# A change to a kernel

A Trainium2 kernel in raw Bass. Each change is traced through the code before it is run; then its result is given, and at the end why.

## The inputs

The reference program's inputs, by name, type and shape:

~~~text
L0_attn_x: float32 [4, 256, 256]
L0_attn_W_qkvz: float32 [12288, 256]
L0_attn_W_ba: float32 [64, 256]
L0_attn_conv_w: float32 [8192, 4]
L0_attn_dt_bias: float32 [32]
L0_attn_A_log: float32 [32]
L0_attn_norm_w: float32 [128]
L0_attn_W_out: float32 [256, 4096]
L0_ffn_sw1: float32 [2, 256, 176]
L0_ffn_sb1: float32 [2, 176]
L0_ffn_sw2: float32 [2, 176, 256]
L0_ffn_sb2: float32 [2, 256]
L0_ffn_rw1: float32 [32, 256, 176]
L0_ffn_rb1: float32 [32, 176]
L0_ffn_rw2: float32 [32, 176, 256]
L0_ffn_rb2: float32 [32, 256]
L0_ffn_router_w: float32 [256, 32]
L0_ffn_router_b: float32 [32]
~~~

## The kernel

This version passes the check below. Parts that the changes do not touch are left out, as marked.

~~~python
from contextlib import ExitStack
import numpy as np
import concourse.bass as bass
from concourse import mybir
F32 = mybir.dt.float32
F16 = mybir.dt.float16
U8 = mybir.dt.uint8
ALU = mybir.AluOpType
ACT = mybir.ActivationFunctionType
AX = mybir.AxisListType.X
P = 128
B, S, D = 4, 256, 256
# ... lines 13 to 16 left out
TOK = B * S
# ... lines 18 to 52 left out
TABLE = [
    ("y0", 1, 2, 2), ("ss", 0, 0, 2), ("acc", 0, 3, 3), ("end", 20, None, 3), ("g", 1, 2, 2), ("lo", 1, None, 1), ("y1", 1, 2, 2),
    ("ln", 0, 0, 2), ("n16", 0, 0, 1), ("weights", 1, None, 1), ("rr", 1, 2, 2), ("kk", 0, 1, 1), ("rex", 0, 0, 2),
    ("evict", 17, None, 1), ("y2", 1, 2, 2), ("ht", 0, 0, 2), ("kk", 1, 1, 1), ("eye", 1, 2, 1), ("fill", 0, None, 0), ("exp", 0, 1, 1),
    ("mask", 0, 1, 1), ("rest", 0, None, 0), ("nt", 0, 1, 1), ("cross", 0, 1, 1), ("cw", 0, None, 0), ("at", 0, 0, 1), ("o", 0, 1, 2),
    ("evict", 0, None, 0), ("n16", 0, 1, 1), ("at", 1, 0, 1), ("tap", 0, None, 0), ("vn", 1, 2, 2), ("w", 0, 0, 1), ("tap", 1, None, 0),
    ("sqr", 0, 1, 2), ("end", 32, None, 2), ("fill", 1, None, 0), ("hth", 0, 0, 2), ("t", 0, 0, 1), ("hsum", 0, 1, 2),
    ("rest", 1, None, 0), ("cap", 0, 2, 1), ("tap", 2, None, 0), ("x", 1, 0, 1), ("u", 0, 0, 1), ("xe", 1, 0, 1), ("fill", 2, None, 0),
    ("qx", 0, 0, 1), ("evict", 1, None, 0), ("hz", 0, 1, 2), ("w", 1, 0, 1), ("htl", 0, 0, 2), ("t", 1, 0, 1), ("rest", 2, None, 0),
    ("tap", 3, None, 0), ("at", 0, 1, 1), ("x", 2, 0, 1), ("ss", 0, 1, 2), ("xe", 2, 0, 1), ("u", 1, 0, 1), ("qx", 1, 0, 1),
    ("exb", 0, 1, 1), ("tap", 4, None, 0), ("w", 2, 0, 1), ("ln", 0, 1, 2), ("at", 1, 1, 1), ("row", 0, 2, 1), ("proj", 0, 0, 2),
    ("t", 2, 0, 1), ("nl", 0, 0, 1), ("rex", 0, 1, 2), ("tap", 5, None, 0), ("evict", 2, None, 0), ("kk", 0, 2, 1), ("u", 2, 0, 1),
    ("cap", 1, 2, 1), ("acc", 0, 0, 2), ("exp", 0, 2, 1), ("x", 3, 0, 1), ("ht", 0, 1, 2), ("kk", 1, 2, 1), ("fill", 3, None, 0),
    ("tap", 6, None, 0), ("hth", 0, 1, 2), ("xe", 3, 0, 1), ("rest", 3, None, 0), ("mask", 0, 2, 1), ("htl", 0, 1, 2),
    ("tap", 7, None, 0), ("w", 3, 0, 1), ("cross", 0, 2, 1), ("evict", 3, None, 0), ("o", 0, 2, 2), ("t", 3, 0, 1), ("nl", 0, 1, 1),
    ("cap", 0, 3, 1), ("tap", 8, None, 0), ("cap", 1, 3, 1), ("u", 3, 0, 1), ("x", 4, 0, 1), ("sqr", 0, 2, 2), ("proj", 0, 1, 2),
    ("nt", 0, 2, 1), ("xe", 4, 0, 1), ("hsum", 0, 2, 2), ("hz", 0, 2, 2), ("exb", 0, 2, 1), ("n16", 0, 2, 1), ("w", 4, 0, 1),
    ("tap", 9, None, 0), ("exp", 0, 3, 1), ("fill", 4, None, 0), ("qx", 0, 1, 1), ("t", 4, 0, 1), ("rest", 4, None, 0), ("nl", 0, 2, 1),
    ("tap", 10, None, 0), ("x", 5, 0, 1), ("ss", 0, 2, 2), ("u", 4, 0, 1), ("xe", 5, 0, 1), ("at", 0, 2, 1), ("evict", 4, None, 0),
    ("tap", 11, None, 0), ("w", 5, 0, 1), ("qx", 1, 1, 1), ("ln", 0, 2, 2), ("t", 5, 0, 1), ("fill", 5, None, 0), ("wo", 1, None, 1),
    ("tap", 12, None, 0), ("exb", 0, 3, 1), ("rest", 5, None, 0), ("rex", 0, 2, 2), ("end", 33, None, 2), ("row", 0, 0, 0),
    ("at", 1, 2, 1), ("row", 0, 3, 1), ("acc", 0, 1, 2), ("x", 6, 0, 1), ("kk", 0, 3, 1), ("wo", 2, None, 1), ("xe", 6, 0, 1),
    ("tap", 13, None, 0), ("evict", 5, None, 0), ("u", 5, 0, 1), ("kk", 1, 3, 1), ("qx", 0, 2, 1), ("owts", 0, None, 0),
    ("tap", 14, None, 0), ("mask", 0, 3, 1), ("fill", 6, None, 0), ("silu", 0, None, 0), ("tap", 15, None, 0), ("w", 6, 0, 1),
    ("at", 0, 3, 1), ("rest", 6, None, 0), ("u", 6, 0, 1), ("cross", 0, 3, 1), ("tap", 16, None, 0), ("y0", 0, 0, 1), ("o", 0, 3, 2),
    ("end", 34, None, 2), ("g", 0, 0, 1), ("sc", 0, None, 0), ("tap", 17, None, 0), ("evict", 6, None, 0), ("wo", 0, None, 0),
    ("nt", 0, 3, 1), ("y1", 0, 0, 1), ("tap", 18, None, 0), ("n16", 0, 3, 1), ("fill", 7, None, 0), ("sqr", 0, 3, 2), ("end", 0, None, 2),
    ("rr", 0, 0, 1), ("at", 1, 3, 1), ("silu", 1, None, 0), ("tap", 19, None, 0), ("w", 0, 2, 1), ("y2", 0, 0, 1), ("t", 0, 2, 1),
    ("rest", 7, None, 0), ("vn", 0, 0, 1), ("tap", 20, None, 0), ("x", 1, 2, 1), ("evict", 7, None, 0), ("v0s", 0, 0, 1), ("u", 0, 2, 1),
    ("fill", 8, None, 0), ("xe", 1, 2, 1), ("tap", 21, None, 0), ("cap", 0, 0, 0), ("w", 1, 2, 1), ("hsum", 0, 3, 2), ("end", 1, None, 2),
    ("end", 2, None, 2), ("silu", 2, None, 0), ("t", 1, 2, 1), ("p", 0, 0, 1), ("tap", 22, None, 0), ("eye", 0, 0, 0), ("cap", 1, 0, 0),
    ("x", 2, 2, 1), ("rest", 8, None, 0), ("u", 1, 2, 1), ("xe", 2, 2, 1), ("tap", 23, None, 0), ("sq", 0, None, 0), ("cap", 0, 1, 0),
    ("w", 2, 2, 1), ("hz", 0, 3, 2), ("end", 3, None, 2), ("end", 4, None, 2), ("fill", 9, None, 0), ("t", 2, 2, 1),
    ("evict", 8, None, 0), ("rest", 9, None, 0), ("silu", 3, None, 0), ("ht", 0, 2, 2), ("x", 3, 2, 1), ("fill", 10, None, 0),
    ("u", 2, 2, 1), ("xe", 3, 2, 1), ("rest", 10, None, 0), ("r1h", 0, 0, 1), ("evict", 9, None, 0), ("w", 3, 2, 1), ("hth", 0, 2, 2),
    ("end", 35, None, 2), ("t", 3, 2, 1), ("fill", 11, None, 0), ("evict", 10, None, 0), ("htl", 0, 2, 2), ("end", 36, None, 2),
    ("u", 3, 2, 1), ("y0", 1, 0, 1), ("cap", 1, 1, 0), ("x", 4, 2, 1), ("rest", 11, None, 0), ("xe", 4, 2, 1), ("qx", 1, 2, 1),
    ("fill", 14, None, 0), ("g", 1, 0, 1), ("w", 4, 2, 1), ("nl", 0, 3, 1), ("evict", 11, None, 0), ("t", 4, 2, 1), ("y1", 1, 0, 1),
    ("hi", 0, None, 0), ("u", 4, 2, 1), ("qx", 0, 3, 1), ("evict", 14, None, 0), ("x", 5, 2, 1), ("fill", 12, None, 0), ("rr", 1, 0, 1),
    ("xe", 5, 2, 1), ("lo", 0, None, 0), ("y2", 1, 0, 1), ("w", 5, 2, 1), ("eye", 1, 0, 0), ("t", 5, 2, 1), ("ss", 0, 3, 2),
    ("u", 5, 2, 1), ("evict", 12, None, 0), ("x", 6, 2, 1), ("fill", 13, None, 0), ("xe", 6, 2, 1), ("vn", 1, 0, 1), ("w", 6, 2, 1),
    ("fill", 15, None, 0), ("evict", 13, None, 0), ("u", 6, 2, 1), ("eye", 0, 2, 0), ("nexp", 0, None, 0), ("y0", 0, 2, 1),
    ("proj", 0, 2, 2), ("end", 40, None, 1), ("qx", 1, 3, 1), ("g", 0, 2, 1), ("nmul", 0, None, 0), ("qsq", 0, None, 0), ("ln", 0, 3, 2),
    ("end", 5, None, 2), ("end", 6, None, 2), ("end", 7, None, 2), ("end", 8, None, 2), ("y1", 0, 2, 1), ("exb", 0, 0, 0),
    ("evict", 15, None, 0), ("acc", 0, 2, 2), ("row", 0, 1, 0), ("kk", 0, 0, 0), ("exp", 0, 0, 0), ("rr", 0, 2, 1), ("kk", 1, 0, 0),
    ("rex", 0, 3, 2), ("end", 9, None, 2), ("y2", 0, 2, 1), ("mask", 0, 0, 0), ("fill", 16, None, 0), ("vn", 0, 2, 1),
    ("end", 30, None, 1), ("fill", 17, None, 0), ("ht", 0, 3, 2), ("cross", 0, 0, 0), ("v0s", 0, 2, 1), ("o", 0, 0, 1), ("hth", 0, 3, 2),
    ("evict", 16, None, 0), ("htl", 0, 3, 2), ("end", 10, None, 2), ("p", 0, 2, 1), ("sqr", 0, 0, 1), ("hi", 1, None, 0), ("hz", 0, 0, 1),
    ("hsum", 0, 0, 1), ("proj", 0, 3, 2), ("end", 11, None, 2), ("end", 12, None, 2), ("end", 37, None, 2), ("end", 38, None, 2),
    ("r1h", 0, 2, 1), ("end", 31, None, 1), ("nt", 0, 0, 0),
# ... lines 103 to 105 left out
def sequence():
    for n in range(-4, HQK + 4):
        for what, k, b, lag in TABLE:
# ... lines 109 to 113 left out
            if what == "end" and g != HQK - 1:
                continue
            if (-1 if what == "weights" else 0) <= g < HQK:
                yield what, k, (None, g)
            if g == 0 and what == "tap" and k % 3 == 2 and k // 3 < GATES:
                yield "gate", k // 3, (None, 0)
def shape_constants():
# ... lines 121 to 128 left out
    eye16 = np.broadcast_to(np.eye(P, dtype=np.float16)[:, None], (P, 5, P)).copy()
    eye16[:, 4] *= -1
# ... lines 131 to 136 left out
    return c32, eye16, lev
def build(nc, x, wqkvz, wba, convw, dtb, alog, normw, wout, wm, b1, b2, rw, rb, c32, eye16, lev, gsc, rowsc, out):
    ctx = ExitStack()
    with ctx:
        def sb(name, shape, dt=F32):
            return ctx.enter_context(nc.sbuf_tensor(name, shape, dt))
        def sem(name):
            return ctx.enter_context(nc.semaphore(name))
# ... lines 145 to 155 left out
        eye = sb("eye", [P, 5, P], F16)
# ... lines 157 to 172 left out
        wo = sb("wo", [P, 2, D])
        wohl = sb("wohl", [P, 2, 2, 2, D], F16)
        cw = sb("cw", [P, 2, 4, 4])
        sil = sb("sil", [P, 4, TOK])
        xn = sil[:, 0:2].rearrange("p a (t d) -> p (a t) d", d=D)
        sq = sb("sq", [P, TOK])
        rs = sq
        qsq = sb("qsq", [P, 2, TOK])
# ... lines 181 to 195 left out
        t16 = sb("t16", [P, 2, 8, P], F16)
        u16 = sb("u16", [P, 2, 8, P], F16)
# ... lines 198 to 210 left out
        hT = hz
        hthl = sb("hthl", [P, 2, 2, 2, 2, P], F16)
        wms = wt[:].rearrange("p k n -> p (k n)").rearrange("p (r n) -> p r n", r=WR)
        b1s = sb("b1s", [P, NK])
        b2s = sb("b2s", [NE, D])
        rws = sb("rws", [P, KT, NE - NSH])
        rbs = sb("rbs", [P, NE - NSH])
        hg = vtok[:].rearrange("p q t v d -> p (q t v d)")[:, 0:HR * 512].rearrange("p (r t) -> p r t", r=HR)
        hid = kq[:].rearrange("p q b k s -> p (q b k s)").bitcast(F16)[:, 0:HR * 2 * 512].rearrange(
            "p (r h t) -> p r h t", r=HR, h=2)
        gb = zs[:].rearrange("p q v t -> p (q v t)").rearrange("p (r t) -> p r t", r=GR)
        early = whl[:].rearrange("p h k n -> p (h k n)").rearrange("p (r h n) -> p r h n", r=WR, h=2)
        lent = [early[:, r] for r in range(WR)]
        for whole in (sq[:], kq[:, 1].rearrange("p b k s -> p (b k s)"), vtok[:, 1].rearrange("p t v d -> p (t v d)"),
                      qsq[:].rearrange("p q t -> p (q t)"), nt[:].rearrange("p q v c i -> p (q v c i)"),
                      kqm[:].rearrange("p q c k i -> p (q c k i)"), ex[:].rearrange("p q v c i -> p (q v c i)"),
                      grow[:].rearrange("p q v c i -> p (q v c i)")):
            size = whole.shape[1] // (2 * D)
            parts = whole.bitcast(F16).rearrange("p (r h n) -> p r h n", r=size, h=2)
            lent += [parts[:, r] for r in range(size)]
        ring = len(lent)
        assert ring == HLR + LENT
        late = sil[:, 3]
        lg, lrep, gates = (late[:, n * NT * NE:(n + 1) * NT * NE].rearrange("p (t e) -> p t e", t=NT) for n in range(3))
        m8 = late[:, 3 * NT * NE:3 * NT * NE + NT * 8].rearrange("p (t e) -> p t e", t=NT)
        red = late[:, 3 * NT * NE + NT * 8:3 * NT * NE + NT * 9]
        gTs = wohl[0:NE].rearrange("p q h v n -> p (q h v n)").bitcast(F32)
        gT = sil[0:NE, 2]
        s_const, s_w, s_mconst, s_out = map(sem, ("s_const", "s_w", "s_mconst", "s_out"))
        s_wload_odd = sem("s_wload_odd")
        s_ln, s_lna, s_tp, s_tpe, s_ba, s_gd, s_ga, s_gp = map(
            sem, ("s_ln", "s_lna", "s_tp", "s_tpe", "s_ba", "s_gd", "s_ga", "s_gp"))
        s_tpl, s_small, s_w1x, s_same = sem("s_tpl"), sem("s_small"), sem("s_w1x"), sem("s_same")
# ... lines 244 to 258 stand in the diff
            sem, ("s_y", "s_y0", "s_a", "s_r", "s_vn", "s_p", "s_o", "s_hsq", "s_hz", "s_ss", "s_ln2",
                  "s_rr", "s_ht", "s_op", "s_acc"))
        s_hth, s_htl = sem("s_hth"), sem("s_htl")
        s_mh, s_mt, s_mr, s_hl, s_mo, s_b2 = map(sem, ("s_mh", "s_mt", "s_mr", "s_hl", "s_mo", "s_b2"))
        s_ed, s_ea, s_et, s_gst = ([sem(f"{name}{half}") for half in range(2)] for name in ("s_ed", "s_ea", "s_et", "s_gst"))
        s_wm = [sem(f"s_wm{n}") for n in range(WR)]
        s_gb = [sem(f"s_gb{n}") for n in range(GR)]
        block = ctx.enter_context(nc.Block())
        def grp(gg, off, per, n):
            v = per * off + n
            return v if gg is None else gg * (2 * per) + v
        def wait_g(eng, s, G, per, n):
            gg, off = G
            if gg is None and per * off + n <= 0:
                return
            eng.wait_ge(s, grp(gg, off, per, n))
        def wait_u(eng, s, U, per, n):
            (gg, off), b = U
            wait_g(eng, s, (gg, off), 4 * per, per * b + n)
        def wait_p(eng, s, U, per, n):
            (gg, off), b = U
            wait_g(eng, s, (gg, off), 2 * per, per * (b // 2) + n)
        def apart(eng):
            eng.sem_inc(s_apart[eng.engine], 1)
        def before(G, k):
            return (G[0], G[1] - k)
        def tile_experts(k):
            first = k * P
            while first < (k + 1) * P:
                e = min(first // DH, NE - 1)
                last = (k + 1) * P if e == NE - 1 else min((k + 1) * P, (e + 1) * DH)
                yield e, first - k * P, last - k * P
                first = last
        HALVES = ([(k, 0) for k in range(SKEW)]
# ... lines 293 to 314 left out
        def attention(engine_steps):
            for what, k, U in sequence():
                if what in engine_steps:
                    engine_steps[what](U, k)
# ... lines 319 to 330 left out
        def turn(U):
            return unit_index(U) // 2 % 2
# ... lines 333 to 335 left out
        def _(sp):
            for half in range(2):
                sp.dma_start(xs[:, 4 * half:4 * half + 4], x.rearrange("(h t p) d -> h p t d", p=P, h=2)[half]
                             ).then_inc(s_xin[half], 16)
            sp.dma_start(cst[:], c32).then_inc(s_cst, 16)
            sp.dma_start(wba_sb[:], wba.rearrange("(k p) n -> p k n", p=P)).then_inc(s_const, 16)
            sp.dma_start(wt[:], wqkvz[:, :, 0]).then_inc(s_w, 16)
            sp.dma_start(cw[:, 0], convw[:, 0]).then_inc(s_w, 16)
            sp.dma_start(eye[:], eye16).then_inc(s_const, 16)
            sp.dma_start(sq[:, 0:6 * P], lev.rearrange("p k i -> p (k i)")).then_inc(s_const, 16)
            sp.dma_start(dtb_sb[:], dtb.partition_broadcast(P)).then_inc(s_const, 16)
            sp.dma_start(alog_sb[:], alog.partition_broadcast(P)).then_inc(s_const, 16)
            sp.dma_start(nw_sb[:], normw).then_inc(s_const, 16)
            sp.dma_start(b1s[:], b1).then_inc(s_mconst, 16)
            sp.dma_start(b2s[:], b2).then_inc(s_mconst, 16)
            sp.dma_start(rws[:], rw.rearrange("(k p) n -> p k n", p=P)).then_inc(s_mconst, 16)
            sp.dma_start(rbs[:], rb.partition_broadcast(P)).then_inc(s_mconst, 16)
            def load_group(F):
                q = F[1] % 2
                f = group_index(F)
                s = s_w if q == 0 else s_wload_odd
                wait_g(sp, s_hi, before(F, 1), 2, 2)
                wait_g(sp, s_lo, before(F, 1), 2, 2)
                sp.dma_start(wt[:], wqkvz[:, :, bass.ds(f, 1), :].rearrange("p k o n -> p k (o n)")
                             ).then_inc(s, 16)
                wait_g(sp, s_conv, before(F, 2), TAPS, TAPS)
                sp.dma_start(cw[:, q], convw[:, bass.ds(f, 1)].rearrange("p o k c -> p (o k) c")).then_inc(s, 16)
            def load_out_weights(F, k):
                q, f = F[1] % 2, group_index(F)
                wait_g(sp, s_wos, before(F, 1), 3, 3)
                sp.dma_start(wo[:], wout[:, bass.ds(f, 1)].rearrange("p o v n -> p (o v) n")
                             ).then_inc(s_wo if q == 0 else s_wo_odd, 16)
            def load_row(U):
                (G, b), n = U, unit_index(U)
                wait_u(sp, s_cap, (G, b - 2), 4, 4)
                wait_u(sp, s_exb, (G, b - 2), 1, 1)
# ... lines 372 to 377 stand in the diff
                sp.wait_ge(s_growc, 1)
                sp.dma_start(rowsc.rearrange("(a p) i -> p a i", p=P), grows[:]).then_inc(s_growst, 16)
                sp.wait_ge(s_growst, 16)
                load_row(unit(0, 0))
                load_row(unit(0, 1))
            def next_row(U, k):
                n = unit_index(U)
                if 1 <= n < HQK * B - 1:
                    load_row(unit(0, n + 1))
            def next_weights(F, k):
                if F[1] + 2 < HQK:
                    load_group((None, F[1] + 2))
            def load_weights(k):
                if k >= WR:
                    sp.wait_ge(s_w1x, 3 * (k - WR) + 3)
                elif k == 0:
                    sp.wait_ge(s_hi, 2 * HQK)
                    sp.wait_ge(s_lo, 2 * HQK)
                sp.dma_start(wms[:, k % WR], wm[k]).then_inc(s_wm[k % WR], 16)
            def load_gates(n):
                k, half = HALVES[n]
                if n >= GR:
                    sp.wait_ge(s_mt, n - GR + 1)
                for e, r0, r1 in tile_experts(k):
                    sp.dma_start(gb[r0:r1, n % GR], gsc[e, half * 512:(half + 1) * 512].partition_broadcast(r1 - r0)
                                 ).then_inc(s_gb[n % GR], 16)
            def end(F, i):
                if 30 <= i < 40:
                    load_weights(i - 30)
                if i == 20:
                    sp.wait_ge(s_gst[0], 16)
# ... lines 409 to 415 stand in the diff
                if k - 5 < SKEW:
                    load_gates(k - 5)
            sp.wait_ge(s_gst[1], 16)
            for n in range(SKEW, 2 * NK):
                load_gates(n)
                k, half = HALVES[n]
                if half == 0 and k + 5 < NK:
                    load_weights(k + 5)
            for half in range(2):
                sp.wait_ge(s_ed[half], ED_ALL)
                sp.dma_start(out.rearrange("(h t p) d -> h p t d", p=P, h=2)[half], acc[:, 4 * half:4 * half + 4]).then_inc(s_out, 16)
            sp.wait_ge(s_out, 32)
        def wait_weights(eng, F):
            wait_load(eng, (s_w, s_wload_odd), F, 32)
        def wait_load(eng, by_parity, F, per):
            gg, off = F
            n = per * (off // 2 + 1)
            eng.wait_ge(by_parity[off % 2], n if gg is None else gg * per + n)
        @block.tensor
        def _(pe):
            pe.wait_ge(s_cst, 16)
            def split_product(dst, stationary, moving):
                terms = [(k, h, l) for k in range(2) for h, l in PARTS]
                for n, (k, h, l) in enumerate(terms):
                    mm = nc.tensor.matmul(dst, stationary(h, k), moving(l, k), start=(n == 0),
                                          stop=(n == len(terms) - 1))
                return mm
            def transpose_tokens(first, ready, ready_value):
                for n in range(4):
                    half, k = n // 2, n % 2
                    pe.wait_ge(ready, ready_value[half])
                    if n >= 2:
                        pe.wait_ge(s_tpl, first + n - 1)
# ... lines 449 to 454 left out
            def gate(F, k):
# ... lines 456 to 481 left out
            def fill(F, n):
# ... lines 483 to 486 left out
                if n < 12:
                    if n == 0:
                        wait_g(pe, s_lo, F, 2, 1)
                    projected(F, n, 0)
                    return
                if n < 14:
                    wait_g(pe, s_sq, F, 1, 1)
                    for part in range(2):
                        first = half * 512 + part * 256
                        mm = nc.tensor.matmul(dst[:, part * 256:(part + 1) * 256], ones, sq[:, first:first + 256],
# ... lines 497 to 503 left out
            def rest(F, n):
                if n == 0:
                    wait_g(pe, s_lo, F, 2, 2)
                projected(F, n, 1).then_inc(s_fill, 1)
            def kk(U, part):
                (G, b), q = U, U[0][1] % 2
                if part == 1:
                    if unit_index(U) <= LATER:
                        wait_u(pe, s_mask, (G, b - 1), 1, 1)
                    wait_u(pe, s_acc, (G, b - LATER - 1), 1, 1)
                    nc.tensor.matmul(KB_BANK.rearrange("p (k c i) -> p k c i", k=2, c=2)[:, :, 0], kq[:, q, b, 0, P:S], kq[:, q, b, :, P:S],
                                     start=True, stop=True).then_inc(s_kk, 1)
# ... lines 516 to 522 left out
                if unit_index(U) <= BEHIND:
                    wait_u(pe, s_mask, (G, b - 1), 1, 1)
                    wait_u(pe, s_cross, (G, b - 1), 1, 1)
# ... lines 526 to 529 left out
                mm.then_inc(s_kk, 1)
            def x(U, n):
                N, T = n16[:, turn(U)], t16[:, turn(U)]
# ... lines 533 to 537 left out
            def w(U, n):
                (G, b), N, Ut, X = U, n16[:, turn(U)], u16[:, turn(U)], x16[:]
                if n == 0:
                    wait_u(pe, s_n16, (G, b + 1), 1, 1)
                    wait_p(pe, s_xev, (G, b - 2), 6, 6)
                    wait_p(pe, s_uup, (G, b - 2), 7, 7)
                    for m in range(8):
                        nc.tensor.matmul(X_BANK[:, m * 64:(m + 1) * 64], N[:, m], halves(eye[:], 0)[:, 4, :, 0],
                                         start=True, stop=True)
                    mm = nc.tensor.matmul(packed(WT_BANK, 0), eye[:, 4], halves(N, 0)[:, :, :, 1], start=True, stop=True)
# ... lines 548 to 562 left out
                mm.then_inc(s_wtm, 1)
            FOUR = [(two, v) for two in range(2) for v in range(2)]
            def y0_(U, c):
# ... lines 566 to 573 left out
                for n, (two, v) in enumerate(FOUR):
                    rhs = v16[:, q, b + two, v] if c == 0 else r1h[:, two, v]
                    mm = nc.tensor.matmul(Y_BANK[:, n * P:(n + 1) * P], u16[:, turn(U), 4 * two + 2 * v + c], rhs,
                                          start=True, stop=True)
                mm.then_inc(s_y, 1)
            def y1_(U, c):
                G, b = U
                wait_p(pe, s_y0, U, 2, c + 1)
                wait_u(pe, s_nl, (G, b + 1), 1, 1)
# ... lines 583 to 585 left out
                nc.tensor.matmul(R_BANK[:, :], eye[:, 0], guess, start=(c == 0), stop=False, skip_group_check=True)
                for n, (two, v) in enumerate(FOUR):
                    for part in (n16, nl16):
                        mm = nc.tensor.matmul(R_BANK[:, n * P:(n + 1) * P], part[:, turn(U), 4 * two + 2 * v + c], y0[:, two, v],
                                              start=False, stop=(part is nl16), skip_group_check=True)
                mm.then_inc(s_a, 1)
                nc.tensor.matmul(Y_BANK[:, :], eye[:, 0], guess, start=True, stop=False, skip_group_check=True)
            def y2_(U, c):
                wait_p(pe, s_r, U, 2, c + 1)
                for n, (two, v) in enumerate(FOUR):
                    mm = nc.tensor.matmul(Y_BANK[:, n * P:(n + 1) * P], u16[:, turn(U), 4 * two + 2 * v + c], rr[:, two, v],
                                          start=False, stop=True, skip_group_check=True)
                mm.then_inc(s_y, 1)
            def p(U, _):
                G, b = U
                wait_u(pe, s_qx, (G, b + 1), 2, 2)
                wait_p(pe, s_v0s, U, 1, 1)
                wait_p(pe, s_r, U, 2, 1)
                for n, (two, v) in enumerate(FOUR):
                    mm = nc.tensor.matmul(R_BANK[:, n * P:(n + 1) * P], qx[:, nth((G, b + two)), v, 0], v0s[:, turn(U), two, v],
                                          start=(n == 0), stop=False, skip_group_check=True)
                mm.then_inc(s_p, 1)
            def o(U, _):
                G, b = U
                wait_p(pe, s_vn, U, 2, 2)
                wait_u(pe, s_at, U, 2, 2)
                wait_u(pe, s_qx, U, 2, 2)
                if unit_index(U) + BEHIND < HQK * B:
                    wait_u(pe, s_mask, (G, b + BEHIND), 1, 1)
                    wait_u(pe, s_cross, (G, b + BEHIND), 1, 1)
                else:
                    wait_u(pe, s_ln2, (G, b - 1), 1, 1)
                for v in range(2):
                    for c in range(2):
                        dst = KQ_BANK[:, (2 * v + c) * P:(2 * v + c + 1) * P]
                        mm = nc.tensor.matmul(dst, vn[:, turn(U), b % 2, v, c], at[:, nth(U), v, c],
                                              start=(v == 0 and c == 0), stop=(c == 0), skip_group_check=True)
                        if c == 1:
                            mm = nc.tensor.matmul(dst, v0s[:, turn(U), b % 2, v], qx[:, nth(U), v, 1], start=False, stop=True,
                                                  skip_group_check=True)
                mm.then_inc(s_o, 1)
            def ss(U, _):
                G, b = U
                wait_u(pe, s_hsum, U, 1, 1)
# ... lines 630 to 633 left out
            def proj(U, _):
                (G, b), q = U, U[0][1] % 2
                wait_u(pe, s_acc, (G, b - 1), 1, 1)
                if unit_index(U) + LATER < HQK * B:
                    wait_u(pe, s_mask, (G, b + LATER), 1, 1)
# ... lines 639 to 673 left out
            def end(F, i):
                end_of(0, i)
            attention({"gate": gate, "fill": fill, "rest": rest, "kk": kk, "x": x, "w": w, "y0": y0_, "y1": y1_, "y2": y2_, "p": p,
                       "o": o, "ss": ss, "proj": proj, "end": end})
# ... lines 678 to 720 left out
        def _(act):
# ... lines 722 to 741 left out
            def gate(F, k):
# ... lines 743 to 761 left out
            def evict(F, n):
# ... lines 763 to 767 left out
                if n < 8:
# ... lines 769 to 776 left out
                    ins = nc.scalar.activation(sil[:, i, half * 512:(half + 1) * 512], src[:, :], ACT.Copy,
                                               scale=cw[:, q, i, 3:4])
# ... lines 779 to 787 left out
                else:
                    wait_g(act, s_r, before(F, 2), 4, 4)
                    t = 2 * (n - 14)
                    wait_g(act, s_y, before(F, 2), 8, 8)
# ... lines 792 to 794 left out
            def high_weights(F, k):
                F = following(F)
                if F is not None:
                    wait_weights(act, F)
                    wait_g(act, s_fill, before(F, 1), FILLS, PROJECTED)
                    nc.scalar.mul(whl[:, 0, k], wt[:, k], SPLIT).then_inc(s_hi, 1)
            def silu(F, i):
# ... lines 802 to 805 left out
                else:
                    q = F[1] % 2
                    wait_g(act, s_kk, before(F, 2), 8, 8)
                    wait_g(act, s_qsq, before(F, 2), 1, 1)
# ... lines 810 to 815 left out
            def cap(U, v):
# ... lines 817 to 819 left out
                wait_u(act, s_nt, (G, b - 2), 1, 1)
                wait_u(act, s_at, (G, b - 2), 2, 2)
# ... lines 822 to 825 left out
            def row_factors(U, _):
# ... lines 827 to 829 left out
                wait_u(act, s_qx, (G, b - 2), 2, 2)
                nc.scalar.activation(exb[:, w], grow[:, w, :, 1], ACT.Exp).then_inc(s_exb, 1)
            def factors(U, _):
# ... lines 833 to 835 left out
                nc.scalar.activation(exw, exw, ACT.Exp, scale=-1.0).then_inc(s_exp, 1)
            def cross_(U, _):
                (G, b), w = U, parity(U)
                wait_u(act, s_kk, U, 2, 1)
                wait_u(act, s_mask, U, 1, 1)
                wait_u(act, s_qx, (G, b - 2), 2, 2)
                nc.scalar.copy(cross[:, w], KQ_BANK[:, :].rearrange("p (k c i) -> p k c i", k=2, c=2)[:, :, 1]
                               ).then_inc(s_cross, 1)
            def high_n(U, _):
                G, b = U
                wait_u(act, s_nt, U, 1, 1)
                wait_p(act, s_a, (G, b - 4), 2, 2)
                nc.scalar.copy(n16[:, turn(U), 4 * (b % 2):4 * (b % 2) + 4].rearrange("p m i -> p (m i)"),
                               nt[:, parity(U)].rearrange("p v c i -> p (v c i)")).then_inc(s_n16, 1)
            def xe(U, n):
                G, b = U
                wait_p(act, s_x, U, 6, n)
                if n == 1:
                    wait_p(act, s_wtm, (G, b - 2), 6, 6)
                else:
                    wait_p(act, s_wtm, U, 6, n - 1)
# ... lines 857 to 862 left out
            def guess(U, c):
                G, b = U
                wait_p(act, s_y, U, 4, 2 * c + 1)
# ... lines 866 to 870 left out
            def solved(U, c):
                G, b = U
                wait_p(act, s_y, U, 4, 2 * c + 2)
                wait_u(act, s_o, (G, b - 3), 1, 1)
                nc.scalar.copy(vn[:, turn(U), :, :, c].rearrange("p b v d -> p (b v) d"),
# ... lines 876 to 930 left out
            def end(F, i):
                end_of(0, i)
            attention({"gate": gate, "evict": evict, "hi": high_weights, "silu": silu, "nexp": norm, "cap": cap, "exb": row_factors,
                       "exp": factors, "cross": cross_, "n16": high_n, "xe": xe, "g": guess, "vn": solved,
                       "sqr": squares, "ln": log_mean, "rex": inverse_root, "hth": high_output, "end": end})
# ... lines 936 to 953 left out
        def _(dve):
# ... lines 955 to 973 left out
            def split_small(weights, n, width):
                nc.vector.tensor_scalar(weights, weights, SPLIT, None, ALU.mult).then_inc(s_small, 1)
                dve.wait_ge(s_small, n + 1)
                nc.vector.tensor_copy(small_hl[:, 0, :, 0:width], weights).then_inc(s_small, 1)
                dve.wait_ge(s_small, n + 2)
                nc.vector.tensor_tensor(small_hl[:, 1, :, 0:width], weights, small_hl[:, 0, :, 0:width],
# ... lines 980 to 999 left out
            def gate(F, k):
                if k == 0:
# ... lines 1002 to 1004 left out
                    by_tile = dtb_sb[:].unsqueeze(1).to_broadcast([P, NT, HV])
# ... lines 1006 to 1010 left out
                elif k == 1:
# ... lines 1012 to 1017 left out
                    rate = alog_sb[:].unsqueeze(2).to_broadcast([P, HV, NT])
# ... lines 1019 to 1039 left out
            def tap(F, nj):
# ... lines 1041 to 1047 left out
                nc.vector.scalar_tensor_tensor(out=dst[:, :, late:S], in0=src[:, :, 0:S - late],
                                               scalar=cw[:, q, i, 3 - late:4 - late], in1=dst[:, :, late:S],
                                               op0=ALU.mult, op1=ALU.add).then_inc(s_conv, 1)
            def low_weights(F, k):
                F = following(F)
                if F is not None:
                    wait_g(dve, s_hi, F, 2, k + 1)
                    wait_g(dve, s_fill, before(F, 1), FILLS, PROJECTED)
                    nc.vector.scalar_tensor_tensor(out=whl[:, 1, k], in0=wt[:, k], scalar=SPLIT, in1=whl[:, 0, k],
                                                   op0=ALU.mult, op1=ALU.subtract).then_inc(s_lo, 1)
            def scalars(F, _):
                q, f = F[1] % 2, group_index(F)
                if F[1] == 0:
                    dve.wait_ge(s_gd, GD_SCAL)
                    dve.wait_ge(s_gcol, 1)
                wait_g(dve, s_v0s, before(F, 2), 2, 2)
                wait_g(dve, s_cap, before(F, 2), 16, 16)
                nc.vector.tensor_copy(sc[:, q], scal[:, :, bass.ds(f * 2, 2), :]).then_inc(s_sc, 1)
            def norm(F, _):
                q = F[1] % 2
                wait_g(dve, s_kk, before(F, 2), 8, 8)
                wait_g(dve, s_rs, F, 1, 1)
                nc.vector.tensor_tensor(kq[:, q, :, 0], sil[:, 2].rearrange("p (b s) -> p b s", b=B),
                                        rs[:, :].rearrange("p (b s) -> p b s", b=B), ALU.mult).then_inc(s_kq, 1)
            def mask(U, _):
                (G, b), w = U, parity(U)
                wait_u(dve, s_at, (G, b - 2), 2, 2)
                wait_u(dve, s_nt, (G, b - 2), 1, 1)
                wait_u(dve, s_kk, U, 2, 2)
                nc.vector.tensor_tensor(kqm[:, w], products[:, :].rearrange("p (c k h i) -> p c k h i", c=2, k=2, h=2)[:, :, :, 0],
                                        mask2.unsqueeze(1).to_broadcast([P, 2, 2, P]), ALU.mult).then_inc(s_mask, 1)
            def decayed(U, _):
                (G, b), w = U, parity(U)
                wait_u(dve, s_exp, U, 1, 1)
                wait_u(dve, s_mask, U, 1, 1)
                wait_u(dve, s_nl, (G, b - 2), 1, 1)
                wait_u(dve, s_n16, (G, b - 2), 1, 1)
                nc.vector.tensor_tensor(nt[:, w], ex[:, w],
                                        kqm[:, w, :, 0].unsqueeze(1).to_broadcast([P, 2, 2, P]), ALU.mult
                                        ).then_inc(s_nt, 1)
            def by4(k, n):
                return levm[:, k].rearrange("p (a c) -> p a c", c=1 << n).unsqueeze(1).to_broadcast(
                    [P, 8, 64 >> n, 1 << n])
# ... lines 1091 to 1097 stand in the diff
                                          ).then_inc(s_tup, 1)
            def u(U, n):
# ... lines 1100 to 1106 stand in the diff
                if n < 6:
                    nc.vector.copy_predicated(halves(Ut, n)[:, :, :, 1], by4(2 * n + 1, n), packed(WT_BANK, n)
                                              ).then_inc(s_uup, 1)
                else:
                    nc.vector.tensor_copy(Ut[0:64, :, 64:128], WT_BANK[0:64, :].rearrange("p (m c) -> p m c", m=8)
                                          ).then_inc(s_uup, 1)
            def values(U, c):
                (G, b), q = U, U[0][1] % 2
                return vtok[:, q].rearrange("p (b c) v d -> p b c v d", c=2)[:, b:b + 2, c]
            def residual(U, c):
                G, b = U
                wait_p(dve, s_a, U, 2, c + 1)
                if c == 0:
                    wait_p(dve, s_y, (G, b - 2), 4, 4)
                else:
                    wait_p(dve, s_y, U, 4, 2)
                nc.vector.tensor_tensor(rr[:], values(U, c), R_BANK[:, :].rearrange("p (b v d) -> p b v d", b=2, v=2),
                                        ALU.subtract).then_inc(s_r, 1)
            def right_side(U, _):
                G, b = U
                wait_p(dve, s_p, U, 1, 1)
                wait_p(dve, s_y, (G, b - 2), 4, 4)
                nc.vector.tensor_tensor(r1h[:], values(U, 1), R_BANK[:, :].rearrange("p (b v d) -> p b v d", b=2, v=2),
                                        ALU.subtract).then_inc(s_r1h, 1)
            def hz_(U, _):
                (G, b), q = U, U[0][1] % 2
                wait_u(dve, s_hsq, U, 1, 1)
                wait_u(dve, s_htl, (G, b - 2), 1, 1)
                wait_g(dve, s_empty, G, FILLS, max(RANK[n] for n in range(8, 12)) + 1)
                nc.vector.scalar_tensor_tensor(out=hz[:, parity(U)].rearrange("p (v s) -> p v s", v=2),
                                               in0=KQ_BANK[:, :].rearrange("p (v s) -> p v s", v=2), scalar=SPLIT_T,
                                               in1=zs[:, q, :, b * S:(b + 1) * S], op0=ALU.mult, op1=ALU.mult).then_inc(s_hz, 1)
            def ht_(U, _):
# ... lines 1140 to 1156 left out
            nc.vector.tensor_copy(levm[:].rearrange("p k i -> p (k i)"),
                                  sq[:, 0:6 * P]).then_inc(s_levm, 1)
# ... lines 1159 to 1161 left out
            def end_of(half, i):
# ... lines 1163 to 1217 left out
                elif i == 13:
                    score = lg[:, these, NPAD:]
                    dve.wait_ge(s_et[half], ET_SCORE)
                    step_end(nc.vector.scalar_tensor_tensor(
                        out=score, in0=FB[0][:, 0:128].rearrange("p (t e) -> p t e", t=4), scalar=UNSPLIT,
                        in1=rbs[:].unsqueeze(1).to_broadcast([P, 4, 32]), op0=ALU.mult, op1=ALU.add))
# ... lines 1224 to 1226 left out
                    step_end(nc.vector.tensor_tensor(score, score, red[:, these].unsqueeze(2).to_broadcast([P, 4, 32]), ALU.subtract))
# ... lines 1228 to 1240 left out
                elif i == 17:
# ... lines 1242 to 1249 left out
                    step_end(nc.vector.tensor_tensor(chosen, chosen, red[:, these].unsqueeze(2).to_broadcast([P, 4, 32]), ALU.mult))
# ... lines 1251 to 1271 left out
            def end(F, i):
                end_of(0, i)
            attention({"gate": gate, "tap": tap, "lo": low_weights, "sc": scalars, "nmul": norm, "mask": mask, "nt": decayed, "t": t,
                       "u": u, "rr": residual, "r1h": right_side, "hz": hz_, "ht": ht_,
                       "acc": acc_, "end": end})
# ... lines 1277 to 1314 left out
        def _(pool):
# ... lines 1316 to 1322 left out
            def scale_cw(F, _):
                q = F[1] % 2
                wait_weights(pool, F)
                apart(pool)
                nc.gpsimd.tensor_scalar(cw[:, q], cw[:, q], UNSPLIT, None, ALU.mult).then_inc(s_cw, 1)
            def out_weights(F, k):
                q = F[1] % 2
                if k == 0:
                    wait_load(pool, (s_wo, s_wo_odd), F, 16)
                    apart(pool)
                    nc.gpsimd.tensor_scalar(wo[:], wo[:], nw_sb[:, 0:1], SPLIT, ALU.mult, ALU.mult).then_inc(s_wos, 1)
                    return
                wait_g(pool, s_wos, F, 3, k)
                wait_g(pool, s_op, before(F, 2), 4, 4)
                if k == 1:
                    nc.gpsimd.tensor_copy(wohl[:, q, 0], wo[:]).then_inc(s_wos, 1)
                else:
                    nc.gpsimd.tensor_tensor(wohl[:, q, 1], wo[:], wohl[:, q, 0], ALU.subtract).then_inc(s_wos, 1)
            def low_output(U, _):
                G, b = U
                wait_u(pool, s_hth, U, 1, 1)
                wait_u(pool, s_op, (G, b - 2), 1, 1)
                nc.gpsimd.tensor_tensor(hthl[:, parity(U), 1].rearrange("p v c i -> p (v c i)"), hT[:, parity(U)],
                                        hthl[:, parity(U), 0].rearrange("p v c i -> p (v c i)"), ALU.subtract).then_inc(s_htl, 1)
            def square(F, _):
                wait_g(pool, s_silu, F, 4, 3)
                wait_g(pool, s_kq, before(F, 1), 1, 1)
                nc.gpsimd.tensor_tensor(sq[:, :], sil[:, 2], sil[:, 2], ALU.mult).then_inc(s_sq, 1)
            def square_q(F, _):
                q = F[1] % 2
                wait_g(pool, s_silu, F, 4, 4)
                wait_g(pool, s_hsum, before(F, 2), 4, 4)
                src = kq[:, q, :, 1]
                nc.gpsimd.tensor_tensor(qsq[:, q].rearrange("p (b s) -> p b s", b=B), src, src, ALU.mult).then_inc(s_qsq, 1)
            def square_sum(U, _):
                (G, b), q = U, U[0][1] % 2
                wait_g(pool, s_qsq, G, 1, 1)
                wait_u(pool, s_hsq, U, 1, 1)
# ... lines 1361 to 1377 stand in the diff
                wait_u(pool, s_n16, U, 1, 1)
                wait_p(pool, s_a, (G, b - 4), 2, 2)
                nc.gpsimd.tensor_tensor(nl16[:, turn(U), these], nt[:, parity(U)].rearrange("p v c i -> p (v c) i"),
                                        n16[:, turn(U), these], ALU.subtract).then_inc(s_nl, 1)
            def carried(U, _):
                (G, b), q = U, U[0][1] % 2
                wait_p(pool, s_vn, U, 2, 1)
                wait_u(pool, s_o, (G, b - 3), 1, 1)
                decay = sc[:, q, C_ELB].rearrange("p v (b c) -> p b v c", c=2)[:, b:b + 2, :, 0:1].to_broadcast([P, 2, 2, P])
                nc.gpsimd.tensor_tensor(v0s[:, turn(U)], vn[:, turn(U), :, :, 0], decay, ALU.mult).then_inc(s_v0s, 1)
            def attention_part(U, v):
                (G, b), w = U, parity(U)
                wait_u(pool, s_exp, U, 1, 1)
                wait_u(pool, s_mask, U, 1, 1)
                wait_u(pool, s_o, (G, b - AHEAD), 1, 1)
                nc.gpsimd.tensor_tensor(at[:, nth(U), v], kqm[:, w, :, 1], ex[:, w, v], ALU.mult).then_inc(s_at, 1)
            def carried_part(U, v):
                (G, b), w = U, parity(U)
                wait_u(pool, s_exb, U, 1, 1)
                wait_u(pool, s_cross, U, 1, 1)
                wait_u(pool, s_o, (G, b - AHEAD), 1, 1)
                nc.gpsimd.tensor_tensor(qx[:, nth(U), v], cross[:, w], exb[:, w, v].unsqueeze(1).to_broadcast([P, 2, P]),
                                        ALU.mult).then_inc(s_qx, 1)
            def split_weights(k):
                src, high, low = wms[:, k % WR], lent[k % ring][:, 0], lent[k % ring][:, 1]
                pool.wait_ge(s_wm[k % WR], 16 * (k // WR) + 16)
                if k == 0:
                    wait_g(pool, s_fill, (None, HQK - 1), FILLS, PROJECTED)
                if k == WR:
                    pool.wait_ge(s_kq, HQK)
                if k == HLR:
                    pool.wait_ge(s_kk, 2 * B * HQK)
                if k == EARLY:
                    pool.wait_ge(s_acc, B * HQK)
                if k >= ring:
                    pool.wait_ge(s_mo, PLACE[k - ring, 1] + 1)
                nc.gpsimd.tensor_scalar(src, src, SPLIT, 1.0, ALU.mult, ALU.mult).then_inc(s_w1x, 1)
                pool.wait_ge(s_w1x, 3 * k + 1)
                nc.gpsimd.tensor_copy(high, src).then_inc(s_w1x, 1)
                pool.wait_ge(s_w1x, 3 * k + 2)
                nc.gpsimd.tensor_tensor(low, src, high, ALU.subtract).then_inc(s_w1x, 1)
            def end(F, i):
                if i == 40:
                    pool.wait_ge(s_hz, B * (HQK - 1))
                    for n in range(SAME):
# ... lines 1423 to 1429 stand in the diff
def kernel(**inputs):
    import concourse.bacc as bacc
    from concourse.bass_utils import run_bass_kernel_spmd
    a = {k: np.asarray(v) for k, v in inputs.items()}
    at = lambda n: a["L0_attn_" + n]
    ff = lambda n: a["L0_ffn_" + n]
    both = lambda n: np.concatenate([ff("s" + n), ff("r" + n)], axis=0)
    c32, eye16, lev = shape_constants()
    wba = at("W_ba").reshape(HQK, 2, 2, D).transpose(1, 0, 2, 3).reshape(2 * HV, D).T
    cw = at("conv_w")
    cq, ck, cv = (c.reshape(HQK, -1, HD, 4) for c in (cw[:2048], cw[2048:4096], cw[4096:]))
    convw = np.concatenate([cv, ck, cq], axis=1).transpose(2, 0, 1, 3)
    wm = np.zeros((NK, P, 4, P), np.float32)
    w1 = np.zeros((D, NK * P), np.float32)
    w1[:, :NH] = both("w1").transpose(1, 0, 2).reshape(D, NH)
    wm[:, :, 0:2] = w1.reshape(KT, P, NK, P).transpose(2, 1, 0, 3)
    w2 = np.zeros((NK * P, D), np.float32)
    w2[:NH] = both("w2").reshape(NH, D)
    wm[:, :, 2:4] = w2.reshape(NK, P, 2, P)
    wm = wm.reshape(NK, P, 4 * P)
    b1 = np.zeros((NK * P,), np.float32)
    b1[:NH] = both("b1").reshape(NH)
    b1 = b1.reshape(NK, P).T
    feeds = {
        "x": at("x").reshape(TOK, D),
        "wqkvz": at("W_qkvz").T.reshape(KT, P, HQK, GW).transpose(1, 0, 2, 3),
        "wba": wba,
        "convw": convw,
        "dtb": at("dt_bias"),
        "alog": at("A_log"),
        "normw": at("norm_w").reshape(P, 1),
        "wout": at("W_out").reshape(D, HQK, 2, HD).transpose(3, 1, 2, 0),
        "wm": wm,
# ... lines 1463 to 1467 left out
        "eye16": eye16,
# ... lines 1469 to 1483 left out
~~~

## The check

Each version is built for the chip and then run in the instruction-level simulator with its race detector on. The run must end, and the outputs must be finite and agree with the reference within bounds. A version can fail by a data race, a semaphore race, a deadlock, NaN or inf, wrong values, a read of memory that it has not written, or a refusal by the build. The simulator fills memory that was never written with NaN and refuses most reads of bytes that still belong to an earlier tile.

## Change 1, to the kernel above

~~~diff
--- before.py
+++ after.py
@@ -244,15 +244,16 @@
         s_cw, s_cst, s_xin = sem("s_cw"), sem("s_cst"), [sem(f"s_xin{half}") for half in range(2)]
         s_grow, s_growc, s_growst, s_gcol = map(sem, ("s_grow", "s_growc", "s_growst", "s_gcol"))
         s_lnb, s_cap, s_v16 = sem("s_lnb"), sem("s_cap"), sem("s_v16")
-        s_exb, s_qx, s_v0s, s_hi, s_lo, s_ut, s_qsq, s_hsum = map(
-            sem, ("s_exb", "s_qx", "s_v0s", "s_hi", "s_lo", "s_ut", "s_qsq", "s_hsum"))
+        s_exb, s_qx, s_v0s, s_hi, s_lo, s_qsq, s_hsum = map(
+            sem, ("s_exb", "s_qx", "s_v0s", "s_hi", "s_lo", "s_qsq", "s_hsum"))
+        s_tu, s_ut = ([sem(f"{name}{n}") for n in range(2)] for name in ("s_tu", "s_ut"))
         s_row = (sem("s_row"), sem("s_row_odd"))
         s_levm, s_wo, s_wo_odd = sem("s_levm"), sem("s_wo"), sem("s_wo_odd")
         s_apart = {e: sem(f"s_apart{n}") for n, e in enumerate((nc.vector.engine, nc.scalar.engine, nc.gpsimd.engine))}
         s_fill, s_empty, s_conv, s_silu, s_sq, s_rs, s_kq, s_sc, s_wos = map(
             sem, ("s_fill", "s_empty", "s_conv", "s_silu", "s_sq", "s_rs", "s_kq", "s_sc", "s_wos"))
-        s_kk, s_mask, s_cross, s_exp, s_at, s_nt, s_n16, s_nl, s_tu = map(
-            sem, ("s_kk", "s_mask", "s_cross", "s_exp", "s_at", "s_nt", "s_n16", "s_nl", "s_tu"))
+        s_kk, s_mask, s_cross, s_exp, s_at, s_nt, s_n16, s_nl = map(
+            sem, ("s_kk", "s_mask", "s_cross", "s_exp", "s_at", "s_nt", "s_n16", "s_nl"))
         s_x, s_xev, s_wlm, s_wtm, s_tup, s_uup, s_r1h = map(
             sem, ("s_x", "s_xev", "s_wlm", "s_wtm", "s_tup", "s_uup", "s_r1h"))
         s_y, s_y0, s_a, s_r, s_vn, s_p, s_o, s_hsq, s_hz, s_ss, s_ln2, s_rr, s_ht, s_op, s_acc = map(
@@ -372,6 +373,15 @@
                 sp.dma_start(grow[:, n % 2].rearrange("p v c i -> p v (c i)"),
                              rowsc.rearrange("(g v t) i -> g v (t i)", v=2, t=NT)[G[1], :, b * S:(b + 1) * S]
                              .partition_broadcast(P)).then_inc(s_row[n % 2], 16)
+            def start_inverse(U, which):
+                G, b = U
+                whole = eye16[:, 0:4].unsqueeze(1).to_broadcast([P, 2, 4, P])
+                if which == 0:
+                    wait_p(sp, s_wtm, (G, b - 4), 6, 6)
+                    sp.dma_start(t16[:, turn(U)].rearrange("p (b m) i -> p b m i", b=2), whole).then_inc(s_tu[turn(U)], 16)
+                else:
+                    wait_p(sp, s_y, (G, b - 4), 4, 4)
+                    sp.dma_start(u16[:, turn(U)].rearrange("p (b m) i -> p b m i", b=2), whole).then_inc(s_ut[turn(U)], 16)
             def gate(F, k):
                 if k < GATES - 1:
                     return
@@ -409,7 +419,7 @@
                     sp.wait_ge(s_hz, B * (HQK - 1))
                     for n in range(SAME, GR // 2):
                         load_gates(n)
-            attention({"gate": gate, "row": next_row, "weights": next_weights, "owts": load_out_weights, "end": end})
+            attention({"gate": gate, "row": next_row, "weights": next_weights, "owts": load_out_weights, "eye": start_inverse, "end": end})
             sp.wait_ge(s_hz, B * HQK)
             for k in range(EARLY, SKEW + 5):
                 load_weights(k)
@@ -1091,7 +1101,7 @@
             def t(U, n):
                 wait_p(dve, s_wlm, U, 6, n + 1)
                 if n == 0:
-                    wait_p(dve, s_tu, U, 1, 1)
+                    wait_g(dve, s_tu[turn(U)], U[0], 16, 16)
                 else:
                     wait_p(dve, s_tup, U, 6, n)
                 nc.vector.copy_predicated(halves(t16[:, turn(U)], n)[:, :, :, 0], by4(2 * n, n), packed(X_BANK, n)
@@ -1100,7 +1110,7 @@
                 Ut = u16[:, turn(U)]
                 if n == 0:
                     wait_p(dve, s_wlm, U, 6, 1)
-                    wait_p(dve, s_ut, U, 1, 1)
+                    wait_g(dve, s_ut[turn(U)], U[0], 16, 16)
                 else:
                     wait_p(dve, s_wtm, U, 6, n)
                     wait_p(dve, s_uup, U, 7, n)
@@ -1361,17 +1371,6 @@
                 h = hsq[:, parity(U)].rearrange("p (v s) -> p v s", v=2)
                 nc.gpsimd.tensor_tensor(h, h, qsq[:, q, b * S:(b + 1) * S].unsqueeze(1).to_broadcast([P, 2, S]), ALU.add
                                         ).then_inc(s_hsum, 1)
-            def start_inverse(U, which):
-                G, b = U
-                whole = eye[:, 0:4].unsqueeze(1).to_broadcast([P, 2, 4, P])
-                if which == 0:
-                    wait_p(pool, s_wtm, (G, b - 4), 6, 6)
-                    apart(pool)
-                    nc.gpsimd.tensor_copy(t16[:, turn(U)].rearrange("p (b m) i -> p b m i", b=2), whole).then_inc(s_tu, 1)
-                else:
-                    wait_p(pool, s_y, (G, b - 4), 4, 4)
-                    apart(pool)
-                    nc.gpsimd.tensor_copy(u16[:, turn(U)].rearrange("p (b m) i -> p b m i", b=2), whole).then_inc(s_ut, 1)
             def low_n(U, _):
                 G, b = U
                 these = slice(4 * (b % 2), 4 * (b % 2) + 4)
@@ -1423,7 +1422,7 @@
                         nc.gpsimd.memset(gb[:, n], GATED / NSH).then_inc(s_same, 1)
                 elif i >= 30:
                     split_weights(i - 30)
-            attention({"cw": scale_cw, "wo": out_weights, "htl": low_output, "sq": square, "qsq": square_q, "hsum": square_sum, "eye": start_inverse, "nl": low_n,
+            attention({"cw": scale_cw, "wo": out_weights, "htl": low_output, "sq": square, "qsq": square_q, "hsum": square_sum, "nl": low_n,
                        "v0s": carried, "at": attention_part, "qx": carried_part, "end": end})
             for k in range(EARLY, NK):
                 split_weights(k)
~~~

### Trace

1. The diff, hunk by hunk.
 - Hunk 1: `s_tu` and `s_ut` change from one semaphore each to lists of two; the total rises by two.
 - Hunk 2: `start_inverse` now sits in the SP block. It fills `t16[:, turn]` or `u16[:, turn]` by DMA from the DRAM input `eye16` and adds 16 to `s_tu[turn]` or `s_ut[turn]`.
 - Hunk 3: SP's `attention` table gains "eye".
 - Hunk 4: `t` at n == 0 waits on `s_tu[turn(U)]` with `wait_g(..., U[0], 16, 16)`.
 - Hunk 5: `u` at n == 0 does the same on `s_ut[turn(U)]`.
 - Hunk 6: Pool's `start_inverse` goes, with its waits on `s_wtm` and `s_y` and two `apart(pool)` calls.
 - Hunk 7: Pool's table loses "eye".

2. Names and semaphore count. `s_ut` leaves one map and `s_tu` another; both are recreated as lists, so no name is bound twice and tuple lengths still match (7 and 7, 8 and 8). The printed semaphores number a little over a hundred plus WR and GR, so two more should fit among the 256 on the core, of which some are reserved, unless those rings are huge. `s_tu` and `s_ut` have no printed user beyond the changed ones. The waits in lines 533 to 537 and 548 to 562 are left out.

3. Is the new DMA legal? `eye16` is built as [P, 5, P] fp16 and was already loaded whole into `eye`, an SBUF tensor of that shape. `eye16[:, 0:4].unsqueeze(1).to_broadcast([P, 2, 4, P])` reads 512 contiguous elements twice per partition. The destination is `[P, 8, P]` split into `p b m i`, that is 1024 fp16 elements, matching 2*4*128. The dtypes are equal, so no cast is needed on a hardware queue. The Trainium skill's page on DMA allows a source to repeat bytes and objects only to a destination that names an element twice; here each is named once. The partition is dim 0 on the SBUF side. `turn(U)` is `unit_index(U) // 2 % 2`, and SP already uses `unit_index` the same way. The operand closes as legal.

4. Are the data the same? Old source: `eye[:, 0:4]`, loaded from `eye16` and left unchanged by every printed line. New source: the same bytes in DRAM, an input that nothing printed writes. The fifth, negated block is excluded in both. Values agree, and the old need for `s_const` before reading `eye` disappears for this operation.

5. Semaphore values. TABLE holds eye with b = 0 and b = 2 for both k, so each group issues one fill per buffer per turn. A group has 4 units, thus two pairs: b = 0 is turn 0 and b = 2 is turn 1. Hence each of the four semaphores gets 16 per group. `wait_g(s, (None, g), 16, 16)` gives 16*g + 16: 16 for g = 0, 96 for g = 5, 16*HQK for the last. These are exactly the totals after that group's fill.

6. Could two DMAs be in flight on one semaphore, so that a partial count is met by the wrong transfer? The Trainium skill's DMA page warns of exactly this for a shared semaphore. Take `s_tu[0]`. Before issuing for group g, SP runs `wait_p(sp, s_wtm, (G, b - 4), 6, 6)` with b = 0: 12*g + 6*(-2) + 6 = 12g - 6, that is all w steps through pair 2g-2, the previous user of turn 0. That pair's `t` n = 0 already waited for the full 16*g. The chain from t to w runs through `s_tup`, though its PE waits are left out. For g = 0 the value is -6 and the wait is skipped, rightly, as there is no earlier user. For b = 2: 12g + 6*(-1) + 6 = 12g, pairs through 2g-1, again the last user of turn 1. For `s_ut`, 8g - 4 at b = 0 and 8g at b = 2 require all four y increments of the last user. So only one DMA per semaphore is outstanding, which splitting by turn was needed for: fills for turns 0 and 1 can overlap.

7. Does the DMA overwrite operands still being read? `t16[:, turn]` is read by PE in x; step 6's count includes w 6, which comes after the last x. TensorE matmuls complete in program order by the skill's tensor page, so earlier x reads are done too. `u16[:, turn]` is read by w, y0 and y2; the fourth `s_y` comes from `y2_` with c = 1, the last reader. DVE writes by `t` and `u` precede the PE reads that consumed them. These guards sat before the Pool copy and moved intact to SP.

8. Does every consumer see the landed data? `t` n = 0 and `u` n = 0 wait for the full 16 multiple on DVE; later t and u steps follow on DVE. PE gets the buffers through `s_tup` and `s_uup`. w with n = 0 reads only `n16` and `eye`. No printed reader bypasses DVE.

9. Can SP, one in-order queue, now deadlock through head-of-line waiting? Each wait has to point backward in `sequence()`. Taking lag as the group offset (lines 109 to 113 are left out):
 - ("eye",1,2,1) at trip n is group n-1 and needs y2 (1,2) of group n-2: ("y2",1,2,2) stands just earlier in the same trip.
 - ("eye",0,0,0) needs w 6 b 0 of group n-1: ("w",6,0,1) is earlier.
 - ("eye",1,0,0) needs ("y2",1,0,1), two entries earlier.
 - ("eye",0,2,0) needs ("w",6,2,1), earlier.
 The users come later: ("t",0,0,1) and ("u",0,0,1) a trip later, ("t",0,2,1) a trip later, ("u",0,2,1) in the same trip after ("eye",1,2,1).

10. Could SP's other waits, standing before an eye, depend on it? weights at trip n loads group n+1: it needs hi and lo through group n (lo 1 of lag 1 stands just before it) and taps of group n-1. row b = 0 loads b = 1 and needs exb b = 3 of the former group, placed just before; row b = 1 needs exb b = 0, also before; rows b = 2 and b = 3 need exb 1 and 2, before. owts needs wo 1 and wo 2 of lag 1, both earlier. SP's `gate` waits for `s_growc` and the store at trip 0; the first eye comes after tap 22, and cap b = 0 already needs that gate's row. The blocking "end" entries on SP run from trip HQK, after the last eye: ("end",30,None,1) follows ("eye",1,2,1), and end 20 is at HQK+2. No cycle is found.

11. What did Pool lose? Its waits on `s_wtm` and `s_y`. `low_n` guards `nl16` with its own `s_a` wait; `carried` has `s_vn` and `s_o`; `attention_part` and `carried_part` have `s_o`; `split_weights` has `s_kk` and `s_acc`. `apart(pool)` only increments a semaphore with no printed waiter. No remaining Pool write leans on the removed waits in the printed lines.

12. Weighing. No printed line yields a fault. The riskiest access is the DMA write of `u16[:, turn]` against PE's reads, closed by `wait_p(sp, s_y, (G, b - 4), 4, 4)`; its count is closed by the per-turn semaphore. What remains is an unseen use of the old semaphore names. The forecast is a pass.

Verdict before the run: it passes the check (chance of passing: 88 in 100).

### Result

The version passed the check.

## Why change 1 passed

A near version failed with a semaphore race:

~~~text
SemaphoreRace: DVE (I-19314) waits for semaphore $161 s_tu >= 16, which can be met by SP (I-77) (incremented it to 16) and also by SP (I-79) (incremented it to 32): on hardware the wait may pass after either.
~~~

From that version to this one (the hunks that bear on the fault; one other is left out):

~~~diff
--- before.py
+++ after.py
@@ -245,6 +245,7 @@
         s_grow, s_growc, s_growst, s_gcol = map(sem, ("s_grow", "s_growc", "s_growst", "s_gcol"))
         s_lnb, s_cap, s_v16 = sem("s_lnb"), sem("s_cap"), sem("s_v16")
-        s_exb, s_qx, s_v0s, s_hi, s_lo, s_ut, s_qsq, s_hsum = map(
-            sem, ("s_exb", "s_qx", "s_v0s", "s_hi", "s_lo", "s_ut", "s_qsq", "s_hsum"))
+        s_exb, s_qx, s_v0s, s_hi, s_lo, s_qsq, s_hsum = map(
+            sem, ("s_exb", "s_qx", "s_v0s", "s_hi", "s_lo", "s_qsq", "s_hsum"))
+        s_tu, s_ut = ([sem(f"{name}{n}") for n in range(2)] for name in ("s_tu", "s_ut"))
         s_row = (sem("s_row"), sem("s_row_odd"))
         s_levm, s_wo, s_wo_odd = sem("s_levm"), sem("s_wo"), sem("s_wo_odd")
@@ -378,8 +379,8 @@
                 if which == 0:
                     wait_p(sp, s_wtm, (G, b - 4), 6, 6)
-                    sp.dma_start(t16[:, turn(U)].rearrange("p (b m) i -> p b m i", b=2), whole).then_inc(s_tu, 16)
+                    sp.dma_start(t16[:, turn(U)].rearrange("p (b m) i -> p b m i", b=2), whole).then_inc(s_tu[turn(U)], 16)
                 else:
                     wait_p(sp, s_y, (G, b - 4), 4, 4)
-                    sp.dma_start(u16[:, turn(U)].rearrange("p (b m) i -> p b m i", b=2), whole).then_inc(s_ut, 16)
+                    sp.dma_start(u16[:, turn(U)].rearrange("p (b m) i -> p b m i", b=2), whole).then_inc(s_ut[turn(U)], 16)
             def gate(F, k):
                 if k < GATES - 1:
@@ -1101,5 +1102,5 @@
                 wait_p(dve, s_wlm, U, 6, n + 1)
                 if n == 0:
-                    wait_p(dve, s_tu, U, 16, 16)
+                    wait_g(dve, s_tu[turn(U)], U[0], 16, 16)
                 else:
                     wait_p(dve, s_tup, U, 6, n)
@@ -1110,5 +1111,5 @@
                 if n == 0:
                     wait_p(dve, s_wlm, U, 6, 1)
-                    wait_p(dve, s_ut, U, 16, 16)
+                    wait_g(dve, s_ut[turn(U)], U[0], 16, 16)
                 else:
                     wait_p(dve, s_wtm, U, 6, n)
~~~

The easiest place to break is the completion count of the two fills. For group 0 SP's guard `wait_p(sp, s_wtm, (G, b - 4), 6, 6)` works out to -6 at b = 0 and 0 at b = 2, so `wait_g` returns at once. Both `t16` fills can then be in flight together. With one `s_tu`, DVE's wait for 16 has two possible sources, which is what the message reports: I-77 takes the semaphore to 16 and I-79 to 32.

The version that passes increments `s_tu[turn(U)]` and `s_ut[turn(U)]`, and waits with `wait_g(dve, s_tu[turn(U)], U[0], 16, 16)`. Each semaphore gets one fill per group, so group g needs 16g + 16.

The next fill of the same turn is held back until the previous user is finished: `s_wtm` at 12g - 6 or 12g, and `s_y` at 8g - 4 or 8g. The previous user's DVE work had already waited for the full count, so one transfer at most is open per semaphore. The same guards keep the DMA from overwriting operands that PE still reads.

The message shows the ambiguous wait, and the Trainium skill's DMA page advises against the sharing behind it: one semaphore per in-flight slot, since engines of a later DMA can fill an earlier count.

On a chip. No chip run of this version is shown, and a pass in the simulator leaves that open.

The trace in hindsight. The forecast was right. Step 6 decided it: it recounted 12g - 6 and 12g, found one open DMA per semaphore, and said that fills of turns 0 and 1 can overlap, which the near version's message confirms. Steps 6, 7 and 8 lean on left-out waits and reads in `x` and `w`, and steps 9 and 10 on the left-out lines of `sequence()`. The pass settles, for the simulator, the doubt about unseen uses of the old names and about a hang on SP's queue.

To carry over. When a buffer fill moves from a compute engine to a DMA queue, count how many fills can be in flight before any guard binds, and give each such slot its own semaphore with waits recounted per slot in steps of 16.
